# A change to a kernel

A Trainium2 kernel in Tile. Each change is traced through the code before it is run; then its result is given, and at the end why.

## The inputs

The reference program's inputs, by name, type and shape:

~~~text
L0_attn_x: float32 [1, 4096, 256]
L0_attn_Wq: float32 [256, 256]
L0_attn_bq: float32 [256]
L0_attn_Wk: float32 [256, 256]
L0_attn_bk: float32 [256]
L0_attn_Wv: float32 [256, 256]
L0_attn_bv: float32 [256]
L0_attn_Wo: float32 [256, 256]
L0_attn_bo: float32 [256]
L0_attn_dp_w1: float32 [256, 128]
L0_attn_dp_b1: float32 [128]
L0_attn_ln_g: float32 [128]
L0_attn_ln_b: float32 [128]
L0_attn_dp_w2: float32 [128, 1]
L0_attn_dp_b2: float32 [1]
L0_attn_g_w1: float32 [1, 16]
L0_attn_g_b1: float32 [16]
L0_attn_g_w2: float32 [16, 1]
L0_attn_g_b2: float32 [1]
L0_ffn_w_shared_in: float32 [256, 512]
L0_ffn_w_shared_out: float32 [256, 256]
L0_ffn_w1_shared: float32 [256, 512]
L0_ffn_w2: float32 [8, 256, 256]
L0_ffn_w_gate: float32 [256, 8]
L0_ffn_gate_bias: float32 [8]
L0_c: float32 [1, 256]
L0_wmod: float32 [256, 1536]
L1_attn_Wq: float32 [256, 256]
L1_attn_Wk: float32 [256, 256]
L1_attn_Wv: float32 [256, 256]
L1_attn_Wb: float32 [256, 4]
L1_attn_Wgamma: float32 [256, 4]
L1_attn_rot_logit: float32 [4]
L1_attn_conv_q: float32 [256, 4]
L1_attn_conv_k: float32 [256, 4]
L1_attn_conv_v: float32 [256, 4]
L1_attn_o_norm_w: float32 [64]
L1_attn_Wo: float32 [256, 256]
L1_attn_frac_conv_w: float32 [4, 256, 2]
L1_attn_frac_gate_w: float32 [256, 1]
L1_attn_frac_gate_b: float32 [1]
L1_attn_mixer_norm_w: float32 [256]
L1_ffn_weight_q: int8 [256, 256]
L1_ffn_weight_scale: float32 [256]
L1_ffn_bias: float32 [256]
L1_c: float32 [1, 256]
L1_wmod: float32 [256, 1536]
~~~

## The kernel

This version passes the check below. Parts that the changes do not touch are left out, as marked.

~~~python
from contextlib import ExitStack
import concourse.bass as bass
import concourse.tile as tile
from concourse import mybir
from concourse._compat import with_exitstack
F32 = mybir.dt.float32
F32R = mybir.dt.float32r
BF16 = mybir.dt.bfloat16
I8 = mybir.dt.int8
I32 = mybir.dt.int32
AF = mybir.ActivationFunctionType
ALU = mybir.AluOpType
AX = mybir.AxisListType
PSUM = bass.MemoryType.PSUM
P = 128
S = 4096
C = 256
NT = S // P
NB = S // 512
MASKED = -1e30
LN_EPS = 1e-5
V_N = 16 * 17 + 15
AHEAD = 4
HIGH = -4096
ROUND = 12582912.0
K_ID = 0
K_ONE = K_ID + P
K_RANK = K_ONE + 1
K_N = K_RANK + 8
C_QK = 0
C_KQ = C_QK + P
C_N = C_KQ + P
D_INC = 0
D_CH = D_INC + P
D_EYE = D_CH + 4
D_N = D_EYE + 16 * 32
LEAD = 26
RATE = 14 / 15
KEPT = 9
# ... lines 40 to 62 left out
class _Net:
    def __init__(self, ctx, tc, a, out):
        self.ctx, self.tc, self.nc, self.a, self.out = ctx, tc, tc.nc, a, out
        self.n = 0
    def t(self, pool, shape, tag, dt=F32, bufs=None):
        self.n += 1
        more = {} if bufs is None else {"bufs": bufs}
        return pool.tile(shape, dt, tag=tag, name=f"{tag}_{self.n}", **more)
    def rows(self, pool, vec, n, tag):
        t = self.t(pool, [P, n], tag)
        self.nc.sync.dma_start(out=t, in_=vec.partition_broadcast(P))
        return t
    def cols(self, pool, vec, n, tag):
        t = self.t(pool, [P, n], tag)
        self.nc.sync.dma_start(out=t, in_=vec.rearrange("(k p) -> p k", p=P))
        return t
    def weight(self, pool, w, n, tag):
        t = self.t(pool, [P, 2, n], tag)
        self.nc.sync.dma_start(out=t, in_=w.rearrange("(k p) n -> p k n", p=P))
        return t
    def power(self, pool, src, n, tag):
        r = self.t(pool, [P, n], tag)
        self.nc.gpsimd.tensor_tensor(r, src, self.mhalf[:, 0:n], ALU.pow)
        return r
    def normed(self, pool, srcs, width, tag):
        nc = self.nc
        st = self.t(pool, [P, 4, 6], tag + "st")
# ... lines 90 to 102 left out
    def transposed(self, psum, tag, src, outs, scale, bias):
        nc = self.nc
        for k in range(2):
            ps = self.t(psum, [P, 512], tag)
            for s in range(4):
                nc.tensor.transpose(
                    ps[:, s * P : (s + 1) * P], src[:, s, k * P : (k + 1) * P], self.ident
                )
            nc.scalar.activation(
                outs[k], ps, AF.Identity, bias=bias[:, k : k + 1], scale=scale[:, k : k + 1]
            )
    def mm(self, out, lhsT, rhs, start=True, skip=False):
        self.tc.keep_in_program_order(
            self.nc.tensor.matmul(out, lhsT, rhs, start=start, stop=True, skip_group_check=skip)
        )
    def setup(self):
        nc, a = self.nc, self.a
        self.const = cp = self.ctx.enter_context(self.tc.tile_pool(name="const", bufs=1))
        self.k = self.t(cp, [P, K_N], "k")
        nc.sync.dma_start(out=self.k, in_=a["const_k"])
        self.ident = self.k[:, K_ID : K_ID + P]
        self.identb = self.t(cp, [P, P], "identb", BF16)
# ... lines 125 to 127 left out
        with self.tc.tile_pool(name="modw", bufs=2) as wp, self.tc.tile_pool(
# ... lines 129 to 131 left out
    def modulation(self, layer, wp, pp):
# ... lines 133 to 142 left out
        ps = self.t(pp, [P, 8], "pc")
        for n, part in enumerate((0, 1, 3, 4)):
            for ch in range(2):
                for k in range(2):
                    nc.tensor.matmul(
                        ps[:, 2 * n + ch : 2 * n + ch + 1],
                        wm[:, k, part * C + ch * P : part * C + (ch + 1) * P],
                        sc[:, k : k + 1],
                        start=(k == 0),
                        stop=(k == 1),
                    )
        col = self.t(cp, [P, 8], f"col{layer}")
        nc.vector.tensor_copy(col, ps)
        for n, name in ((2, "ca"), (6, "cb")):
            nc.vector.tensor_scalar(col[:, n : n + 2], col[:, n : n + 2], 1.0, None, ALU.add)
        m["sa"], m["ca"], m["sb"], m["cb"] = (col[:, 2 * n : 2 * n + 2] for n in range(4))
        for part, name in ((2, "ga"), (5, "gb"), (3, "sbr"), (4, "cbr")):
            if layer == 0 and part in (3, 4):
                continue
            pr = self.t(pp, [P, C], "pr")
# ... lines 163 to 169 left out
            elif name == "cbr":
                nc.vector.tensor_scalar(row, pr, 1.0, None, ALU.add)
            else:
                g = self.t(wp, [P, C], "g")
                nc.vector.tensor_copy(g, pr)
# ... lines 175 to 177 left out
                ng = self.t(wp, [P, C], "ng")
                nc.vector.tensor_scalar(ng, g, -1.0, 0.25, ALU.mult, ALU.max)
                nc.vector.tensor_tensor(ng, ng, g, ALU.max)
                nc.vector.tensor_tensor(row, sign, ng, ALU.mult)
            m[name] = row
        return m
    def attention(self):
        nc, tc, a = self.nc, self.tc, self.a
        ap_ = self.ctx_attn
        self.vall = self.t(ap_, [P, NT, V_N], "vall")
        self.kts = [[self.t(ap_, [P, S], f"kt{i}{p}", F32R) for p in range(2)] for i in range(2)]
        for pair in self.kts:
            for kt in pair:
                nc.gpsimd.memset(kt.bitcast(F32), 1.0)
        nc.gpsimd.memset(self.vall, 1.0)
        dp = self.ctx.enter_context(tc.tile_pool(name="halves", bufs=1, space=bass.MemoryType.DRAM))
# ... lines 194 to 198 left out
        nc.gpsimd.dma_start(out=causal, in_=a["const_causal"])
        self.masks = []
        for at in (C_QK, C_KQ):
            four = self.t(wp, [P, 4, P], f"mask{at}", BF16)
            nc.vector.tensor_copy(four, causal[:, at : at + P].unsqueeze(1).to_broadcast([P, 4, P]))
            self.masks.append(four)
        self.mxs = [self.t(wp, [P, 4, 4, 2 + NB], f"mx{i}") for i in range(2)]
        for m in self.mxs:
            nc.gpsimd.memset(m, MASKED)
        with ExitStack() as c:
            e = c.enter_context
            self.qp = e(tc.tile_pool(name="q", bufs=AHEAD))
            self.pexp = e(tc.tile_pool(name="pexp", bufs=10))
            self.small = e(tc.tile_pool(name="asmall", bufs=2))
            self.ps_e = e(tc.tile_pool(name="ps_e", bufs=3, space=PSUM))
            self.ps_m = e(tc.tile_pool(name="ps_m", bufs=2, space=PSUM))
            self.ps_o = e(tc.tile_pool(name="ps_o", bufs=1, space=PSUM))
            self.interleave([(g, T if g % 2 == 0 else NB - 1 - T) for g in range(4) for T in range(NB)])
    def interleave(self, steps):
        halves = [2 * (4 * T + 3) for _, T in steps]
        start = [sum(halves[:k]) for k in range(len(steps) + 1)]
        order = []
        for k in range(len(steps)):
            order += [(k, False)] * 3 + ([(k - 1, True)] if k else []) + [(k, False)] * (halves[k] - 3)
        order.append((len(steps) - 1, True))
        need = [order.index((k, True)) + 1 for k in range(len(steps))]
        first = [order.index((k, False)) for k in range(len(steps))] + [len(order)]
        streams = {}
        self.q, done, due = {}, 0, 0.0
        def ahead(upto):
            nonlocal done
            while done < upto:
                k, _ = order[done]
                if k not in streams:
                    streams[k] = self.maxima(*steps[k], k)
                next(streams[k], None)
                done += 1
        self.load_keys(1)
        for k in range(AHEAD):
            self.load_queries(*steps[k])
        ahead(need[0])
        due, values, tail = float(done), None, None
        for i, (g, T) in enumerate(steps):
            if i and i + AHEAD - 1 < len(steps):
                self.load_queries(*steps[i + AHEAD - 1])
            if i in (9, 17):
                self.load_keys(g + 1)
            ahead(need[i])
            due = max(due, done)
            limit = first[min(i + AHEAD, len(steps))]
            main = self.weighted(g, T)
            for n in range(halves[i] // 2):
                for half in range(2):
                    made = next(main)
                    at = start[i] + 2 * n + half + 1
                    rates = [
                        (need[k] - due) / max(start[k] - 4 - at, 1)
                        for k in range(i + 1, min(i + AHEAD, len(steps)))
                    ]
                    due = min(due + max([0.0, *rates]), limit)
                    ahead(round(due))
                if tail is not None:
                    tail()
                    tail = None
                if values is not None:
                    tail = values()
                values = made
        tail = values()
        tail()
    def load_keys(self, g, b=None):
        cols = slice(0, S) if b is None else slice(512 * b, 512 * (b + 1))
        for h in range(4):
            pair, par = divmod(h, 2)
            r = 48 * (4 * g + h)
            self.nc.sync.dma_start(
                out=self.kts[g % 2][pair][64 * par : 64 * par + 48, cols].bitcast(F32),
                in_=self.kd[r : r + 48, cols],
            )
    def load_queries(self, g, T):
        cols = slice(512 * T, 512 * (T + 1))
        qs = [self.t(self.qp, [P, 512], f"q{pair}", F32R) for pair in range(2)]
        for h in range(4):
            pair, par = divmod(h, 2)
            r = 48 * (4 * g + h)
            self.nc.sync.dma_start(
                out=qs[pair][64 * par : 64 * par + 48, :].bitcast(F32), in_=self.qd[r : r + 48, cols]
            )
        self.q[g, T] = qs
    def attn_inputs(self):
        nc, tc, a = self.nc, self.tc, self.a
        m = self.mods[0]
        gate = self.t(self.ctx_attn, [P, NT], "gate")
        with tc.tile_pool(name="aw", bufs=1) as wp, tc.tile_pool(name="ain", bufs=2) as ip, tc.tile_pool(
            name="aps", bufs=8, space=PSUM
        ) as pp:
# ... lines 294 to 318 left out
            xs = a["L0_attn_x"].rearrange("o (n p) c -> p (o n) c", p=P)
            for b in range(NB):
                x4 = self.t(ip, [P, 4, C], "x4")
                nc.sync.dma_start(out=x4, in_=xs[:, 4 * b : 4 * b + 4, :])
                xn = self.normed(ip, [x4[:, s, :] for s in range(4)], C, "a")
                cols = slice(512 * b, 512 * (b + 1))
                hT = self.t(ip, [P, 2, 512], "hT")
                self.transposed(pp, "ps", xn, [hT[:, k, :] for k in range(2)], m["ca"], m["sa"])
# ... lines 327 to 329 left out
                ):
                    for ch in range(2):
                        ps = self.t(pp, [P, 512], "ps")
                        for k in range(2):
                            nc.tensor.matmul(
                                ps, w[:, k, ch * P : (ch + 1) * P], hT[:, k, :], start=(k == 0), stop=(k == 1)
                            )
                        full = self.t(ip, [P, 512], "full")
                        nc.scalar.activation(full, ps, AF.Identity, bias=bias[:, ch : ch + 1], scale=scale)
                        half = self.t(ip, [P, 2, 512], "half")
                        nc.vector.tensor_scalar(
                            half[:, 0, :].bitcast(I32), full.bitcast(I32), HIGH, None, ALU.bitwise_and
                        )
                        nc.gpsimd.tensor_tensor(half[:, 1, :], full, half[:, 0, :], ALU.subtract)
                        rows = dst[3 * P * ch : 3 * P * (ch + 1), cols].rearrange("(c i) n -> c i n", i=3)
                        for i, of in kinds:
                            nc.sync.dma_start(out=rows[:, i, :], in_=half[:, of, :])
                self.load_keys(0, b)
                for s2 in range(2):
                    ps = self.t(pp, [P, 2, C], "ps")
# ... lines 350 to 355 left out
                    for s in range(2):
                        nc.vector.tensor_tensor(
                            self.values(4 * b + 2 * s2 + s),
                            ps[:, s, :].rearrange("p (h d) -> p h d", d=16),
                            bv.rearrange("p (h d) -> p h d", d=16),
# ... lines 361 to 372 left out
                for s in range(4):
                    nc.tensor.transpose(pt[:, s * P : (s + 1) * P], hn[:, s, :], self.ident)
                gel = self.t(ip, [P, 512], "gel")
                nc.scalar.activation(gel, pt, AF.Gelu, bias=lnb, scale=lng)
                pd = self.t(pp, [16, 512], "ps")
                nc.tensor.matmul(pd, w2b, gel, start=True, stop=True)
                g16 = self.t(ip, [16, 512], "g16")
                nc.scalar.activation(g16, pd, AF.Gelu, bias=gbias, scale=gw1)
                pg = self.t(pp, [P, 4], "ps")
                for s in range(4):
                    nc.tensor.matmul(
                        pg[:, s : s + 1], g16[:, s * P : (s + 1) * P], gw2, start=True, stop=True
                    )
                nc.vector.tensor_copy(glog[:, 4 * b : 4 * b + 4], pg)
            nc.scalar.activation(gate, glog, AF.Tanh, bias=gb2)
            for n in range(NT):
                v = self.values(n)
                nc.gpsimd.tensor_scalar(v, v, gate[:, n : n + 1], 1.0, ALU.mult, ALU.mult)
    def values(self, n):
        return self.vall[:, n, 0 : 16 * 17].rearrange("p (h d) -> p h d", d=17)[:, :, 0:16]
    def maxima(self, g, T, k):
        nc = self.nc
        kts, qs = self.kts[g % 2], self.q[g, T]
        mx = self.mxs[k % 2]
        def logits(ps, pair, s, at, lo, w, masked=False):
            for par in range(2):
                rows = slice(64 * par, 64 * par + 48)
                self.mm(
                    ps[:, par, at : at + w],
                    qs[pair][rows, s * P : (s + 1) * P],
                    kts[pair][rows, lo : lo + w],
                    start=not masked,
                    skip=masked,
                )
        def largest(ps, pair, s, at, w, col):
            nc.vector.tensor_reduce(mx[:, 2 * pair : 2 * pair + 2, s, col], ps[:, :, at : at + w], AX.X, ALU.max)
        for pair in range(2):
            ps = self.t(self.ps_m, [P, 2, 512], "m")
            for par in range(2):
                self.mm(ps[:, par, :], self.identb, self.masks[0].rearrange("p s k -> p (s k)"), skip=True)
            for s in range(4):
                logits(ps, pair, s, P * s, 512 * T + P * s, P, masked=True)
            nc.vector.tensor_reduce(
                mx[:, 2 * pair : 2 * pair + 2, :, 0],
                ps.rearrange("p h (s k) -> p h s k", k=P),
                AX.X,
                ALU.max,
            )
            yield
            for group in ((1, 3), (2,)):
                ps = self.t(self.ps_m, [P, 2, 512], "m")
                at = 0
                for s in group:
                    logits(ps, pair, s, at, 512 * T, P * s)
                    at += P * s
                at = 0
                for s in group:
                    largest(ps, pair, s, at, P * s, 1)
                    at += P * s
                if T or (pair, group) != (1, (2,)):
                    yield
            for s in range(4):
                for ch in range(T):
                    ps = self.t(self.ps_m, [P, 2, 512], "m")
                    logits(ps, pair, s, 0, 512 * ch, 512)
                    largest(ps, pair, s, 0, 512, 2 + ch)
                    if (pair, s, ch) != (1, 3, T - 1):
                        yield
        nm = self.t(self.small, [P, 4, 4], "nm")
        nc.vector.tensor_reduce(nm, mx[:, :, :, 0 : 2 + T], AX.X, ALU.max, negate=True)
        pad = self.t(self.small, [P, 4, 4, 2], "pad")
        hi = pad[:, :, :, 0].rearrange("p s h -> p h s")
        nc.vector.tensor_scalar(hi.bitcast(I32), nm.bitcast(I32), HIGH, None, ALU.bitwise_and)
        nc.vector.tensor_tensor(pad[:, :, :, 1].rearrange("p s h -> p h s"), nm, hi, ALU.subtract)
        yield
        ps = self.t(self.ps_m, [P, 2, 512], "m")
        for s in range(4):
            self.mm(ps[0:8, 0, s * P : (s + 1) * P], pad[:, s].rearrange("p h z -> p (h z)"), self.ident)
        rows = self.t(self.small, [8, 512], "mrow")
        nc.scalar.copy(rows, ps[0:8, 0, :])
        for h in range(4):
            pair, par = divmod(h, 2)
            nc.sync.dma_start(
                out=qs[pair][64 * par + 48 : 64 * par + 50, :].bitcast(F32), in_=rows[2 * h : 2 * h + 2, :]
            )
        yield
    def weighted(self, g, T):
        nc = self.nc
        kts, qs = self.kts[g % 2], self.q.pop((g, T))
        po = self.t(self.ps_o, [P, 512], "o")
        units = [((j, 0, 512),) for j in range(4 * T)]
        units.append(tuple((4 * T + r, P * r, P) for r in range(4)))
        units.append(((4 * T, P, 384), (4 * T + 2, 384, P)))
        units.append(((4 * T + 1, 256, 256),))
        def times_values(n, es):
            at = 0
            for i, (j, lo, w) in enumerate(units[n]):
                for h in range(4):
                    head = 17 * (4 * g + h)
                    self.mm(
                        po[32 * h : 32 * h + 32, lo : lo + w],
                        self.vall[:, j, head : head + 32],
                        es[h][:, at : at + w],
                        start=(n == 0 and i == 0),
                        skip=True,
                    )
                at += w
            if n + 1 < len(units):
                return None
            ot = self.t(self.small, [P, 512], "ot")
            nc.scalar.copy(ot, po)
            return lambda: self.divided(g, T, ot)
        for n, unit in enumerate(units):
            masked = n == 4 * T
            width = sum(w for _, _, w in unit)
            es = []
            for pair in range(2):
                pss = [self.t(self.ps_e, [P, 512], "e") for par in range(2)]
                if masked:
                    for ps in pss:
                        self.mm(ps, self.identb, self.masks[1].rearrange("p s k -> p (s k)"), skip=True)
                at = 0
                for j, lo, w in unit:
                    for par in range(2):
                        rows = slice(64 * par, 64 * par + 50)
                        self.mm(
                            pss[par][:, at : at + w],
                            kts[pair][rows, j * P : (j + 1) * P],
                            qs[pair][rows, lo : lo + w],
                            start=not masked,
                            skip=masked,
                        )
                    at += w
                for ps in pss:
                    e = self.t(self.pexp, [P, 512], "e")
                    nc.scalar.activation(e[:, 0:width], ps[:, 0:width], AF.Exp)
                    es.append(e)
                yield lambda n=n, es=es: times_values(n, es)
    def divided(self, g, T, ot):
        nc = self.nc
        ps = self.t(self.ps_m, [P, 2, 512], "m")
        pt = ps[:, 0, :].rearrange("p (s h d) -> p s h d", h=4, d=32)
        for s in range(4):
            self.tc.keep_in_program_order(
                nc.tensor.transpose(pt[:, s].rearrange("p h d -> p (h d)"), ot[:, s * P : (s + 1) * P], self.ident)
            )
        rec = self.t(self.small, [P, 4, 4], "rec")
        nc.vector.reciprocal(rec, pt[:, :, :, 16])
        nc.vector.tensor_tensor(
            self.o[:, 4 * T : 4 * T + 4, 64 * g : 64 * (g + 1)].rearrange("p s (h d) -> p s h d", d=16),
            pt[:, :, :, 0:16],
            rec.unsqueeze(3).to_broadcast([P, 4, 4, 16]),
            ALU.mult,
        )
    def mixture(self):
        nc, tc = self.nc, self.tc
        with ExitStack() as c:
            e = c.enter_context
            self.mw = e(tc.tile_pool(name="mw", bufs=1))
            self.ms = e(tc.tile_pool(name="ms", bufs=2))
            self.pa = e(tc.tile_pool(name="mpa", bufs=4, space=PSUM))
            self.pb = e(tc.tile_pool(name="mpb", bufs=4, space=PSUM))
            self.mixture_weights()
            for f in self.before_experts(0):
                f()
            for b in range(NB):
                ahead = self.before_experts(b + 1) if b + 1 < NB else []
                slots = [0, 0, 1, 2, 3, 5, 7, 7, 9, 10, 10, 11, 12, 13, 14, 15, 16, 17]
                for n, f in enumerate(self.experts(b)):
                    f()
                    while ahead and slots[-len(ahead)] <= n:
                        ahead.pop(0)()
    def halves(self, full, high, low, ordered=True):
        nc = self.nc
        cut = self.t(self.ms, [P, 512], "cut")
        ins = nc.vector.tensor_scalar(cut.bitcast(I32), full.bitcast(I32), HIGH, None, ALU.bitwise_and)
        if ordered:
            self.dv(ins)
        nc.scalar.copy(high, cut)
        nc.gpsimd.tensor_tensor(low, full, cut, ALU.subtract)
    def mixture_weights(self):
        nc, a, wp = self.nc, self.a, self.mw
# ... lines 555 to 557 left out
        def load(b):
            nc.sync.dma_start(out=self.x[:, 4 * b : 4 * b + 4, :], in_=xs[:, 4 * b : 4 * b + 4, :])
# ... lines 560 to 570 left out
        for name, tag in (("L0_ffn_w_shared_in", "wsi"), ("L0_ffn_w1_shared", "w1s")):
# ... lines 572 to 574 left out
            for k in range(2):
                self.halves(full[:, k], t[:, 0, k], t[:, 1, k], ordered=False)
            w["in"].append(t)
        w["so"] = self.weight(wp, a["L0_ffn_w_shared_out"], C, "wso")
        nc.gpsimd.tensor_tensor(
# ... lines 580 to 583 left out
        for k in range(2):
            for e in range(0, 8, 2):
                es = slice(e, e + 2)
                full = self.t(self.ms, [P, 2, C], "w2f")
                nc.sync.dma_start(
                    out=full,
                    in_=a["L0_ffn_w2"][es, k * P : (k + 1) * P, :].rearrange("e p c -> p e c"),
                )
                nc.vector.tensor_tensor(full, full, gb2, ALU.mult)
# ... lines 593 to 596 left out
    def before_experts(self, b):
# ... lines 598 to 610 left out
        nm = self.t(sp, [P, 4], "nm")
        xn = self.t(sp, [P, 4, C], "xn", bufs=1)
        def biased(b):
            if b < NB:
                x4 = self.x[:, 4 * b : 4 * b + 4, :]
                nc.gpsimd.tensor_tensor(x4, x4, w["bo"].unsqueeze(1).to_broadcast([P, 4, C]), ALU.add)
        def attended(k):
            ps = self.t(self.pa, [P, 512], "a")
            for s in range(4):
                self.tp(ps[:, s * P : (s + 1) * P], self.o[:, 4 * b + s, k * P : (k + 1) * P], self.ident)
            nc.scalar.copy(oT[:, k, :], ps)
            if k == 0 and b == 0:
                biased(0)
        def projected(half):
            ps = self.t(self.pa, [P, 2, C], "a")
            for s2 in range(2):
                s = 2 * half + s2
                for k in range(2):
                    self.mma(ps[:, s2, :], oT[:, k, s * P : (s + 1) * P], w["o"][:, k, :], k, 2)
            xh = x4[:, 2 * half : 2 * half + 2, :]
            self.dv(nc.vector.tensor_tensor(xh, ps, xh, ALU.add))
            for s in (2 * half, 2 * half + 1):
                self.dv(nc.vector.bn_stats(st[:, s, :], x4[:, s, :]))
        def statistics():
            for s in range(4):
                self.dv(nc.vector.bn_aggr(mv[:, s, :], st[:, s, :]))
            ve = self.t(sp, [P, 4], "ve")
            self.dv(nc.vector.tensor_scalar(ve, mv[:, :, 1], LN_EPS, None, ALU.add))
            nc.gpsimd.tensor_tensor(rs, ve, self.mhalf[:, 0:4], ALU.pow)
            biased(b + 1)
        def applied():
            self.dv(nc.vector.scalar_tensor_tensor(nm, mv[:, :, 0], -1.0, rs, ALU.mult, ALU.mult))
            for s in range(4):
                nc.scalar.activation(
                    xn[:, s, :], x4[:, s, :], AF.Identity, bias=nm[:, s : s + 1], scale=rs[:, s : s + 1]
                )
        def by_channel(k):
            ps = self.t(self.pa, [P, 512], "a")
            for s in range(4):
                self.tp(ps[:, s * P : (s + 1) * P], xn[:, s, k * P : (k + 1) * P], self.ident)
            nc.scalar.activation(
                hT[:, k, :], ps, AF.Identity, bias=m["sb"][:, k : k + 1], scale=m["cb"][:, k : k + 1]
            )
            self.halves(hT[:, k], hs[:, 0, k], hs[:, 1, k])
        def wide(t):
            return t.unsqueeze(2).to_broadcast([P, 4, 8])
# ... lines 657 to 712 left out
        pieces = [
            lambda: attended(0),
            lambda: attended(1),
            lambda: projected(0),
            lambda: projected(1),
            statistics,
# ... lines 719 to 733 left out
        pieces = []
        def shared(x, rows):
            ps = self.t(self.pb, [P, C], "b")
            for k in range(2):
                self.mma(ps, hid0[:, k, rows], w["so"][:, k, :], k, 2)
            self.dv(nc.vector.tensor_tensor(x, ps, x, ALU.add))
# ... lines 740 to 761 left out
    def layer1(self):
        nc, tc, a = self.nc, self.tc, self.a
        with ExitStack() as c:
            e = c.enter_context
            self.wp = wp = e(tc.tile_pool(name="lw", bufs=1))
            self.sp = e(tc.tile_pool(name="ls", bufs=2))
            self.kept = e(tc.tile_pool(name="lk", bufs=KEPT))
            self.dp = e(tc.tile_pool(name="ld", bufs=2, space=bass.MemoryType.DRAM))
            self.pf = e(tc.tile_pool(name="lf", bufs=4, space=PSUM))
            self.pw = e(tc.tile_pool(name="lpw", bufs=1, space=PSUM))
# ... lines 772 to 783 left out
            def alone(b):
                while self.solved < b + 1:
                    next(front, None)
                    self.solving()
# ... lines 788 to 791 left out
            for at in back:
# ... lines 793 to 795 left out
                while ahead >= 1.0:
                    next(front, None)
                    ahead -= 1.0
    def stream(self, parts):
        waiting = []
        def later(n, f, quiet=False):
            waiting.append([n, f, quiet])
        def due(step):
            for w in waiting:
                w[0] -= step
            while any(w[0] <= 0 for w in waiting):
                w = next(w for w in waiting if w[0] <= 0)
                waiting.remove(w)
                w[1]()
                if not w[2]:
                    yield None
        for at in parts(later):
# ... lines 813 to 825 left out
        for src, lo, hi in (("Wb", 0, 4), ("Wgamma", 4, 8), ("frac_gate_w", 8, 9)):
# ... lines 827 to 867 left out
        for half in range(2):
# ... lines 869 to 909 left out
    def norm_block(self, b):
# ... lines 911 to 915 left out
        nm = self.t(sp, [P, 4], "nnm")
        def statistics(ss):
            for s in ss:
                self.dv(nc.vector.bn_stats(st[:, s, :], x4[:, s, :]))
            for s in ss:
                self.dv(nc.vector.bn_aggr(mv[:, s, :], st[:, s, :]))
        def roots():
            ve = self.t(sp, [P, 4], "nve")
            self.dv(nc.vector.tensor_scalar(ve, mv[:, :, 1], LN_EPS, None, ALU.add))
            nc.gpsimd.tensor_tensor(rs, ve, self.mhalf[:, 0:4], ALU.pow)
        def apply():
            self.dv(nc.vector.scalar_tensor_tensor(nm, mv[:, :, 0], -1.0, rs, ALU.mult, ALU.mult))
            self.xn = xn = self.t(sp, [P, 4, C], "nxn", bufs=1)
            for s in range(4):
                nc.scalar.activation(
                    xn[:, s, :], x4[:, s, :], AF.Identity, bias=nm[:, s : s + 1], scale=rs[:, s : s + 1]
                )
        return [lambda: statistics((0, 1)), lambda: statistics((2, 3)), roots, apply]
    def tp(self, out, src, ident):
        self.tc.keep_in_program_order(self.nc.tensor.transpose(out, src, ident))
    def dv(self, ins):
        self.tc.keep_in_program_order(ins)
    def mma(self, out, lhsT, rhs, k, n):
        self.tc.keep_in_program_order(
            self.nc.tensor.matmul(out, lhsT, rhs, start=(k == 0), stop=(k == n - 1))
        )
# ... lines 942 to 984 left out
        for par in range(2):
# ... lines 986 to 1035 left out
        def turned():
            t = self.t(sp, [P, 8, 64], "turned", bufs=1)
            self.dv(
                nc.vector.tensor_tensor(t[:, :, 0:32], by[0][:, :, :, 0], by[1][:, :, :, 1], ALU.subtract)
            )
            self.dv(nc.vector.tensor_tensor(t[:, :, 32:64], by[1][:, :, :, 0], by[0][:, :, :, 1], ALU.add))
            self.dv(nc.vector.tensor_tensor(rot8, rot8, t, ALU.add))
            kept["sq"] = t
            nc.scalar.activation(t, rot8, AF.Square)
# ... lines 1045 to 1062 left out
        for ch in range(2):
# ... lines 1064 to 1072 left out
        for ch in range(2):
# ... lines 1074 to 1091 left out
        def mixed():
            self.dv(nc.vector.scalar_tensor_tensor(mixer, mixer, rg, w["gmw"], ALU.mult, ALU.mult))
            x = self.x[:, 4 * b + s, :]
            nc.gpsimd.tensor_tensor(x, mixer, x, ALU.add)
# ... lines 1096 to 1102 left out
        ps = [self.t(self.pf, [P, 2, 2, P], "f") for _ in range(2)]
# ... lines 1104 to 1116 left out
    def products(self, n, later):
# ... lines 1118 to 1121 left out
        ps = [self.t(self.pf, [P, 2, P], "f") for _ in range(2)]
        for pair in range(2):
# ... lines 1124 to 1126 left out
        L = self.t(sp, [P, 4, P], "L", bufs=1)
        for par in range(2):
# ... lines 1129 to 1138 left out
    def solve(self, b, later):
        nc, sp, w, Ls = self.nc, self.sp, self.w, self.Ls
        T = self.t(sp, [P, 16, 32], "T", bufs=1)
        nc.scalar.copy(T.rearrange("p m r -> p (m r)"), w["masks"][:, D_EYE:])
        def column(j):
# ... lines 1144 to 1154 left out
            self.dv(nc.vector.tensor_tensor(below, below, step[:, 0:m, 0:n], ALU.subtract))
        def last():
            column(30)
            dU = self.t(self.dp, [4, 4, 4, 32, 32], "dU")
            for e in range(2):
                nc.sync.dma_start(
                    out=dU.rearrange("t c h (m e) r -> (t c h) m e r", e=2)[:, :, e, :],
                    in_=T[64 * e : 64 * e + 64],
                )
            for t in range(4):
                for c in range(4):
                    at = slice(32 * c, 32 * c + 32)
                    nc.sync.dma_start(
                        out=self.U[(4 * b + t) % 6][at, :, at], in_=dU[t, c].rearrange("h j r -> j h r")
                    )
            self.solved += 1
        def begin():
            self.columns = [lambda j=j: column(j) for j in range(30)] + [last]
        later(8, begin, quiet=True)
    def solving(self, n=2):
        for f in self.columns[:n]:
            f()
        self.columns = self.columns[n:]
# ... lines 1178 to 1198 left out
    def from_inverse(self, n):
        nc, kept = self.nc, self.tiles[n]
        U = self.U[n % 6]
        ps = self.t(self.pf, [P, 4, P], "f")
# ... lines 1203 to 1263 left out
        ps = [self.t(self.pf, [P, 2, P], "f") for _ in range(2)]
        for pair in range(2):
# ... lines 1266 to 1271 left out
        for par, ps in enumerate(ps):
# ... lines 1273 to 1318 left out
    def normed_outputs(self, n):
        nc, kept = self.nc, self.tiles[n]
        o = kept["o"]
        self.dv(
            nc.vector.tensor_tensor(
                o.rearrange("p (a b) d -> p b a d", b=2),
                kept.pop("po")[:, :, 0:128].rearrange("p b (a d) -> p b a d", d=64),
                kept.pop("ro").rearrange("p (a b) -> p b a", b=2).unsqueeze(3).to_broadcast([P, 2, 2, 64]),
                ALU.mult,
            )
        )
    def outputs_by_channel(self, n):
        nc, kept = self.nc, self.tiles[n]
        ps = self.t(self.pf, [P, 2, P], "f")
        for k in range(2):
            self.tp(ps[:, k, :], kept["o"][:, 2 * k : 2 * k + 2, :].rearrange("p h d -> p (h d)"), self.ident)
        oT = self.t(self.sp, [P, 2, P], "oT")
        nc.scalar.copy(oT, ps)
        kept["oT"] = oT
    def projected(self, n):
        kept = self.tiles[n]
        kept["px"] = ps = self.t(self.pf, [P, C], "f")
        for k in range(2):
            self.mma(ps, kept["oT"][:, k, :], self.w["o"][:, k, :], k, 2)
    def added(self, n):
        nc, sp, kept = self.nc, self.sp, self.tiles[n]
        x = self.x[:, n, :]
        self.dv(nc.vector.tensor_tensor(x, kept.pop("px"), x, ALU.add))
        st = self.t(sp, [P, 6], "yst")
        kept["mv"] = mv = self.t(sp, [P, 2], "ymv")
        self.dv(nc.vector.bn_stats(st, x))
        self.dv(nc.vector.bn_aggr(mv, st))
        ve = self.t(sp, [P, 1], "yve")
        nc.gpsimd.tensor_scalar(ve, mv[:, 1:2], LN_EPS, None, ALU.add)
        kept["rs"] = self.power(sp, ve, 1, "yrs")
    def moved(self, n):
        nc, sp, kept, m = self.nc, self.sp, self.tiles[n], self.mods[1]
        x = self.x[:, n, :]
        kept["y"] = y = self.t(sp, [P, C], "y", bufs=1)
        mean = kept.pop("mv")[:, 0:1]
        self.dv(nc.vector.scalar_tensor_tensor(y, x, mean, m["cbr"], ALU.subtract, ALU.mult))
        self.dv(nc.vector.scalar_tensor_tensor(y, y, kept.pop("rs"), m["sbr"], ALU.mult, ALU.add))
        nc.gpsimd.tensor_tensor(x, x, self.w["bgo"], ALU.add)
        am = self.t(sp, [P, 1], "am")
        self.dv(nc.vector.tensor_reduce(am, y, AX.X, ALU.max, apply_absolute_value=True))
        kept["xs"] = xs = self.t(sp, [P, 1], "xs", bufs=3)
        self.dv(nc.vector.tensor_scalar(xs, am, 1e-6, 1.0 / 127.0, ALU.max, ALU.mult))
    def rounded(self, n):
        nc, sp, kept = self.nc, self.sp, self.tiles[n]
        y = kept.pop("y")
        rq = self.t(sp, [P, 1], "rq")
        self.dv(nc.vector.reciprocal(rq, kept["xs"]))
        self.dv(nc.vector.tensor_scalar(y, y, rq, -128.0, ALU.mult, ALU.max))
        self.dv(nc.vector.tensor_scalar(y, y, 127.0, ROUND, ALU.min, ALU.add))
        kept["xq"] = xq = self.t(sp, [P, C], "xq", BF16)
        self.dv(nc.vector.tensor_scalar(xq, y, ROUND, None, ALU.subtract))
    def rounded_by_channel(self, n):
        nc, kept = self.nc, self.tiles[n]
        ps = self.t(self.pf, [P, 2, P], "f", BF16)
        for k in range(2):
            self.tp(ps[:, k, :], kept["xq"][:, k * P : (k + 1) * P], self.identb)
        kept["xT"] = xT = self.t(self.sp, [P, 2, P], "xT", BF16)
        nc.scalar.copy(xT, ps)
    def multiplied(self, n):
        kept = self.tiles[n]
        kept["pz"] = ps = self.t(self.pf, [P, C], "f")
        for k in range(2):
            self.mma(ps, kept["xT"][:, k, :], self.w["qT"][:, k, :], k, 2)
    def stored(self, n):
        nc, kept = self.nc, self.tiles.pop(n)
        x = self.x[:, n, :]
        z = self.t(self.sp, [P, C], "z", bufs=1)
        self.dv(
            nc.vector.scalar_tensor_tensor(z, kept["pz"], kept["xs"], self.w["wsg"], ALU.mult, ALU.mult)
        )
        nc.gpsimd.tensor_tensor(x, x, z, ALU.add)
        nc.sync.dma_start(out=self.out.rearrange("o (n p) c -> n p (o c)", p=P)[n], in_=x)
@with_exitstack
def two_layers(ctx: ExitStack, tc: tile.TileContext, a: dict, out: bass.AP):
    net = _Net(ctx, tc, a, out)
    net.setup()
    with tc.tile_pool(name="heads", bufs=1) as hp:
        net.o = net.t(hp, [P, NT, C], "o")
        with tc.tile_pool(name="attn", bufs=1) as ap_:
            net.ctx_attn = ap_
            net.attention()
        xp = ctx.enter_context(tc.tile_pool(name="x", bufs=1, side="right"))
        net.x = net.t(xp, [P, NT, C], "x")
        net.mixture()
    net.layer1()
_OUTS = [((1, S, C), "float32")]
def kernel(**inputs):
# ... lines 1411 to 1416 left out
    for name, v in given.items():
# ... lines 1418 to 1421 left out
        args[name] = nc.dram_tensor(
# ... lines 1423 to 1425 left out
    out = nc.dram_tensor("out_0_dram", shape, mybir.dt.from_np(_np.dtype(dtype)), kind="ExternalOutput").ap()
# ... lines 1427 to 1431 left out
~~~

## The check

Each version is built for the chip and then run in the instruction-level simulator with its race detector on. The run must end, and the outputs must be finite and agree with the reference within bounds. A version can fail by a data race, a semaphore race, a deadlock, NaN or inf, wrong values, a read of memory that it has not written, or a refusal by the build. The simulator fills memory that was never written with NaN and refuses most reads of bytes that still belong to an earlier tile. Tile gives a tile its slot at its first write; tiles of one tag take their slots in the order in which the code first writes them, while other ready work may be reordered; a deadlock over slots is found when the kernel is built.

## Change 1, to the kernel above

~~~diff
--- before.py
+++ after.py
@@ -213,7 +213,10 @@
             self.ps_e = e(tc.tile_pool(name="ps_e", bufs=3, space=PSUM))
             self.ps_m = e(tc.tile_pool(name="ps_m", bufs=2, space=PSUM))
             self.ps_o = e(tc.tile_pool(name="ps_o", bufs=1, space=PSUM))
-            self.interleave([(g, T if g % 2 == 0 else NB - 1 - T) for g in range(4) for T in range(NB)])
+            steps = [(0, T) for T in range(4)]
+            for g in range(3):
+                steps += [(g, 7), (g + 1, 0), (g, 6), (g + 1, 1), (g, 5), (g, 4), (g + 1, 2), (g + 1, 3)]
+            self.interleave(steps + [(3, T) for T in (7, 6, 5, 4)])
     def interleave(self, steps):
         halves = [2 * (4 * T + 3) for _, T in steps]
         start = [sum(halves[:k]) for k in range(len(steps) + 1)]
@@ -223,15 +226,18 @@
         order.append((len(steps) - 1, True))
         need = [order.index((k, True)) + 1 for k in range(len(steps))]
         first = [order.index((k, False)) for k in range(len(steps))] + [len(order)]
+        last = {g: max(i for i, step in enumerate(steps) if step[0] == g) for g, _ in steps}
+        lead = 4 + max(n - s for n, s in zip(need, start))
+        rate = len(order) / start[-1]
         streams = {}
-        self.q, done, due = {}, 0, 0.0
+        self.q, done = {}, 0
         def ahead(upto):
             nonlocal done
             while done < upto:
                 k, _ = order[done]
                 if k not in streams:
-                    streams[k] = self.maxima(*steps[k], k)
-                next(streams[k], None)
+                    streams[k] = iter(self.maxima(*steps[k], k))
+                next(streams[k])()
                 done += 1
         self.load_keys(1)
         for k in range(AHEAD):
@@ -241,30 +247,27 @@
         for i, (g, T) in enumerate(steps):
             if i and i + AHEAD - 1 < len(steps):
                 self.load_queries(*steps[i + AHEAD - 1])
-            if i in (9, 17):
-                self.load_keys(g + 1)
+            for of, at in last.items():
+                if at == i - 1 and of + 2 < 4:
+                    self.load_keys(of + 2)
             ahead(need[i])
             due = max(due, done)
             limit = first[min(i + AHEAD, len(steps))]
-            main = self.weighted(g, T)
-            for n in range(halves[i] // 2):
+            for n, (logits, made) in enumerate(self.weighted(g, T)):
                 for half in range(2):
-                    made = next(main)
+                    logits[half]()
                     at = start[i] + 2 * n + half + 1
-                    rates = [
-                        (need[k] - due) / max(start[k] - 4 - at, 1)
-                        for k in range(i + 1, min(i + AHEAD, len(steps)))
-                    ]
-                    due = min(due + max([0.0, *rates]), limit)
+                    soon = (need[i + 1] - due) / max(start[i + 1] - 4 - at, 1) if i + 1 < len(steps) else 0
+                    due = min(due + max(rate, min(2, at * rate + lead - due), soon), limit)
                     ahead(round(due))
-                if tail is not None:
-                    tail()
-                    tail = None
-                if values is not None:
-                    tail = values()
+                    if tail is not None and half == 1:
+                        tail()
+                        tail = None
+                    if values is not None:
+                        tail = values(half)
                 values = made
-        tail = values()
-        tail()
+        values(0)
+        values(1)()
     def load_keys(self, g, b=None):
         cols = slice(0, S) if b is None else slice(512 * b, 512 * (b + 1))
         for h in range(4):
@@ -394,68 +397,75 @@
         nc = self.nc
         kts, qs = self.kts[g % 2], self.q[g, T]
         mx = self.mxs[k % 2]
-        def logits(ps, pair, s, at, lo, w, masked=False):
-            for par in range(2):
-                rows = slice(64 * par, 64 * par + 48)
-                self.mm(
-                    ps[:, par, at : at + w],
-                    qs[pair][rows, s * P : (s + 1) * P],
-                    kts[pair][rows, lo : lo + w],
-                    start=not masked,
-                    skip=masked,
-                )
-        def largest(ps, pair, s, at, w, col):
-            nc.vector.tensor_reduce(mx[:, 2 * pair : 2 * pair + 2, s, col], ps[:, :, at : at + w], AX.X, ALU.max)
+        pieces = []
+        def add(pair, tiles, reduced, masked=False):
+            ps = []
+            def piece():
+                ps.append(self.t(self.ps_m, [P, 2, 512], "m"))
+                if masked:
+                    for par in range(2):
+                        self.mm(
+                            ps[0][:, par, :], self.identb, self.masks[0].rearrange("p s k -> p (s k)"), skip=True
+                        )
+                for s, at, lo, w in tiles:
+                    for par in range(2):
+                        rows = slice(64 * par, 64 * par + 48)
+                        self.mm(
+                            ps[0][:, par, at : at + w],
+                            qs[pair][rows, s * P : (s + 1) * P],
+                            kts[pair][rows, lo : lo + w],
+                            start=not masked,
+                            skip=masked,
+                        )
+                reduced(ps[0])
+            pieces.append(piece)
+        def largest(pair, s, at, w, col):
+            def reduced(ps):
+                nc.vector.tensor_reduce(
+                    mx[:, 2 * pair : 2 * pair + 2, s, col], ps[:, :, at : at + w], AX.X, ALU.max
+                )
+            return reduced
+        def diagonal(pair):
+            def reduced(ps):
+                nc.vector.tensor_reduce(
+                    mx[:, 2 * pair : 2 * pair + 2, :, 0],
+                    ps.rearrange("p h (s k) -> p h s k", k=P),
+                    AX.X,
+                    ALU.max,
+                )
+            return reduced
         for pair in range(2):
-            ps = self.t(self.ps_m, [P, 2, 512], "m")
-            for par in range(2):
-                self.mm(ps[:, par, :], self.identb, self.masks[0].rearrange("p s k -> p (s k)"), skip=True)
-            for s in range(4):
-                logits(ps, pair, s, P * s, 512 * T + P * s, P, masked=True)
-            nc.vector.tensor_reduce(
-                mx[:, 2 * pair : 2 * pair + 2, :, 0],
-                ps.rearrange("p h (s k) -> p h s k", k=P),
-                AX.X,
-                ALU.max,
-            )
-            yield
-            for group in ((1, 3), (2,)):
-                ps = self.t(self.ps_m, [P, 2, 512], "m")
-                at = 0
-                for s in group:
-                    logits(ps, pair, s, at, 512 * T, P * s)
-                    at += P * s
-                at = 0
-                for s in group:
-                    largest(ps, pair, s, at, P * s, 1)
-                    at += P * s
-                if T or (pair, group) != (1, (2,)):
-                    yield
+            add(pair, [(s, P * s, 512 * T + P * s, P) for s in range(4)], diagonal(pair), masked=True)
+            def both(ps, pair=pair):
+                largest(pair, 1, 0, P, 1)(ps)
+                largest(pair, 3, P, 3 * P, 1)(ps)
+            add(pair, [(1, 0, 512 * T, P), (3, P, 512 * T, 3 * P)], both)
+            add(pair, [(2, 0, 512 * T, 2 * P)], largest(pair, 2, 0, 2 * P, 1))
             for s in range(4):
                 for ch in range(T):
-                    ps = self.t(self.ps_m, [P, 2, 512], "m")
-                    logits(ps, pair, s, 0, 512 * ch, 512)
-                    largest(ps, pair, s, 0, 512, 2 + ch)
-                    if (pair, s, ch) != (1, 3, T - 1):
-                        yield
-        nm = self.t(self.small, [P, 4, 4], "nm")
-        nc.vector.tensor_reduce(nm, mx[:, :, :, 0 : 2 + T], AX.X, ALU.max, negate=True)
+                    add(pair, [(s, 0, 512 * ch, 512)], largest(pair, s, 0, 512, 2 + ch))
         pad = self.t(self.small, [P, 4, 4, 2], "pad")
-        hi = pad[:, :, :, 0].rearrange("p s h -> p h s")
-        nc.vector.tensor_scalar(hi.bitcast(I32), nm.bitcast(I32), HIGH, None, ALU.bitwise_and)
-        nc.vector.tensor_tensor(pad[:, :, :, 1].rearrange("p s h -> p h s"), nm, hi, ALU.subtract)
-        yield
-        ps = self.t(self.ps_m, [P, 2, 512], "m")
-        for s in range(4):
-            self.mm(ps[0:8, 0, s * P : (s + 1) * P], pad[:, s].rearrange("p h z -> p (h z)"), self.ident)
-        rows = self.t(self.small, [8, 512], "mrow")
-        nc.scalar.copy(rows, ps[0:8, 0, :])
-        for h in range(4):
-            pair, par = divmod(h, 2)
-            nc.sync.dma_start(
-                out=qs[pair][64 * par + 48 : 64 * par + 50, :].bitcast(F32), in_=rows[2 * h : 2 * h + 2, :]
-            )
-        yield
+        def halves():
+            nm = self.t(self.small, [P, 4, 4], "nm")
+            nc.vector.tensor_reduce(nm, mx[:, :, :, 0 : 2 + T], AX.X, ALU.max, negate=True)
+            hi = pad[:, :, :, 0].rearrange("p s h -> p h s")
+            nc.vector.tensor_scalar(hi.bitcast(I32), nm.bitcast(I32), HIGH, None, ALU.bitwise_and)
+            nc.vector.tensor_tensor(pad[:, :, :, 1].rearrange("p s h -> p h s"), nm, hi, ALU.subtract)
+        last = pieces[-1]
+        pieces[-1] = lambda: (last(), halves())
+        def queries():
+            ps = self.t(self.ps_m, [P, 2, 512], "m")
+            for s in range(4):
+                self.mm(ps[0:8, 0, s * P : (s + 1) * P], pad[:, s].rearrange("p h z -> p (h z)"), self.ident)
+            rows = self.t(self.small, [8, 512], "mrow")
+            nc.scalar.copy(rows, ps[0:8, 0, :])
+            for h in range(4):
+                pair, par = divmod(h, 2)
+                nc.sync.dma_start(
+                    out=qs[pair][64 * par + 48 : 64 * par + 50, :].bitcast(F32), in_=rows[2 * h : 2 * h + 2, :]
+                )
+        pieces.append(queries)
+        return pieces
     def weighted(self, g, T):
         nc = self.nc
         kts, qs = self.kts[g % 2], self.q.pop((g, T))
@@ -464,50 +474,58 @@
         units.append(tuple((4 * T + r, P * r, P) for r in range(4)))
         units.append(((4 * T, P, 384), (4 * T + 2, 384, P)))
         units.append(((4 * T + 1, 256, 256),))
-        def times_values(n, es):
-            at = 0
-            for i, (j, lo, w) in enumerate(units[n]):
+        def times_values(n, es, half):
+            parts, at = [], 0
+            for j, lo, w in units[n]:
+                parts.append((j, lo, w, at))
+                at += w
+            if len(parts) == 1:
+                j, lo, w, at = parts[0]
+                parts = [(j, lo, w // 2, at), (j, lo + w // 2, w // 2, at + w // 2)]
+            some = parts[: len(parts) // 2] if half == 0 else parts[len(parts) // 2 :]
+            for i, (j, lo, w, at) in enumerate(some):
                 for h in range(4):
                     head = 17 * (4 * g + h)
                     self.mm(
                         po[32 * h : 32 * h + 32, lo : lo + w],
                         self.vall[:, j, head : head + 32],
                         es[h][:, at : at + w],
-                        start=(n == 0 and i == 0),
+                        start=(n == 0 and i == 0 and half == 0),
                         skip=True,
                     )
-                at += w
-            if n + 1 < len(units):
+            if half == 0 or n + 1 < len(units):
                 return None
             ot = self.t(self.small, [P, 512], "ot")
             nc.scalar.copy(ot, po)
             return lambda: self.divided(g, T, ot)
-        for n, unit in enumerate(units):
+        def logits(n, es, pair):
             masked = n == 4 * T
-            width = sum(w for _, _, w in unit)
+            pss = [self.t(self.ps_e, [P, 512], "e") for _ in range(2)]
+            if masked:
+                for ps in pss:
+                    self.mm(ps, self.identb, self.masks[1].rearrange("p s k -> p (s k)"), skip=True)
+            at = 0
+            for j, lo, w in units[n]:
+                for par, ps in enumerate(pss):
+                    rows = slice(64 * par, 64 * par + 50)
+                    self.mm(
+                        ps[:, at : at + w],
+                        kts[pair][rows, j * P : (j + 1) * P],
+                        qs[pair][rows, lo : lo + w],
+                        start=not masked,
+                        skip=masked,
+                    )
+                at += w
+            for ps in pss:
+                e = self.t(self.pexp, [P, 512], "e")
+                nc.scalar.activation(e[:, 0:at], ps[:, 0:at], AF.Exp)
+                es.append(e)
+        for n in range(len(units)):
             es = []
-            for pair in range(2):
-                pss = [self.t(self.ps_e, [P, 512], "e") for par in range(2)]
-                if masked:
-                    for ps in pss:
-                        self.mm(ps, self.identb, self.masks[1].rearrange("p s k -> p (s k)"), skip=True)
-                at = 0
-                for j, lo, w in unit:
-                    for par in range(2):
-                        rows = slice(64 * par, 64 * par + 50)
-                        self.mm(
-                            pss[par][:, at : at + w],
-                            kts[pair][rows, j * P : (j + 1) * P],
-                            qs[pair][rows, lo : lo + w],
-                            start=not masked,
-                            skip=masked,
-                        )
-                    at += w
-                for ps in pss:
-                    e = self.t(self.pexp, [P, 512], "e")
-                    nc.scalar.activation(e[:, 0:width], ps[:, 0:width], AF.Exp)
-                    es.append(e)
-                yield lambda n=n, es=es: times_values(n, es)
+            yield (
+                [lambda n=n, es=es, pair=pair: logits(n, es, pair) for pair in range(2)],
+                lambda half, n=n, es=es: times_values(n, es, half),
+            )
     def divided(self, g, T, ot):
         nc = self.nc
         ps = self.t(self.ps_m, [P, 2, 512], "m")
~~~

### Trace

1. Hunks.
- Hunk 1: new `steps`, 32 pairs (g, T); touches `kts[g % 2]`, tags `q0`, `q1`, `mxs`.
- Hunk 2: adds `last`, `lead`, `rate`; `maxima` becomes a list of closures.
- Hunk 3: `load_keys` moves to the step after `last[of]`; new pacing of `due`; `values(half)` runs after each half; `tail` runs at half 1.
- Hunk 4: `maxima` as pieces; tags `m` (`ps_m`, 2 slots), `nm`, `pad`, `mrow`; `pad` is created before the pieces run.
- Hunk 5: `times_values` is split by `half`; `po` (`ps_o`, 1 slot) and its `start` flag; `logits` closure on `ps_e` (3 slots) and `pexp` (10 slots).
- Lines 194 to 198 (`kd`, `qd`, `wp`) are left out.

2. Coverage of steps. Indices 0-3: (0,0..3). 4-11: (0,7),(1,0),(0,6),(1,1),(0,5),(0,4),(1,2),(1,3). 12-19 are the same with g=1, 20-27 with g=2, and 28-31 are (3,7..4). Every (g,T) appears once. `last` = {0:9, 1:17, 2:25, 3:31}.

3. Key reloads. Is a key tile overwritten too early or read too early? `load_keys(2)` is traced at the top of i=10, into `kts[0]`. The last `logits` of group 0 belong to step 9 and are all traced inside step 9; the lagging `values` read `es`, `vall` and `po`, and no key tile. The first group-2 step is 13. In step 9, `limit = first[13]`, and `ahead` runs indices below `upto`, so no piece of stream 13 precedes the load. `load_keys(3)` comes at i=18, the first group-3 step is 21, and the limit in step 17 is `first[21]`. `of + 2 < 4` stops further loads. Rows 48-49 keep the memset 1.0. Both reloads sit between the last old reader and the first new one.

4. Piece count. `next(streams[k])()` has no default, so one call too many would raise. Per pair there are 3 + 4T pieces, so 6 + 8T, plus `queries`. `order` holds `halves[k]` = 8T + 6 False entries and one True entry per k. The totals match at 8T + 7, and the True entry is last and runs `queries`.

5. Queries and their slots. Stream k is created at `first[k]` and reads `self.q[g, T]`. In step i streams up to i+3 may start, and `load_queries(steps[i+3])` is traced at the top of step i; steps 0-3 are preloaded. `need[i]` lies inside stream i+1. The slot taken is that of step i-1, whose readers are all traced earlier. `self.q.pop` runs at the first `next` of `weighted`, after the stream has its reference. Rows 48-49 of `qs` are written by `queries` at `need[i] - 1`, before step i's `logits`.

6. Does `due` stay in range? `limit` is at most `len(order)` = 1088 + 32 = 1120, an integer, so `round(due)` never passes it. At the top of step i, `done` is at most max(`need[i]`, `first[i+3]`), below `first[i+4]`. No index error arises.

7. `pad` and `mxs`. `pad` of stream k is created at `first[k]`, before the `queries` of k-1 read theirs three pieces later. Its slot comes at the first write, in the last False piece of k, by which time `queries` of k-1 is traced. Two slots suffice. `mxs[k % 2]` is read by `halves` of k before stream k+1 starts. Column 1 for s=0 keeps `MASKED`; columns 0 to 1+T are otherwise rewritten. `both` reads offsets 0..128 and 128..512, as the old group (1,3) did.

8. Split `start` on `po`, T ≥ 1. Unit 0 is (0,0,512), split into columns 0..256 and 256..512. Half 0, i=0, has `start` true for each h and writes `po[32h:32h+32, 0:256]`. The Trainium skill, PSUM — Partial Sum Buffer, states that a first matmul clears the written-bits of the whole bank in the quadrants it writes, and that a later matmul without the flag overwrites where the bit is clear. So each h clears quadrant h over all 512 columns. Half 1 has `start` false, finds columns 256..512 clear and overwrites. Unit 1 onward accumulates. The page warns of a second flag in the same bank and quadrant: between the halves only `ps_e` and `ps_m` tiles take flags, and those are other banks. `skip=True` is passed on these matmuls.

9. T = 0. Unit 0 has four parts of width 128. Half 0 takes r=0 (`start`, columns 0..128) and r=1; half 1 takes r=2,3; each later part overwrites cleared columns. Unit 1: half 0 is (0,128,384) at 0, half 1 is (2,384,128) at 384. Unit 2, (1,256,256), splits into lo 256, at 0 and lo 384, at 128, each 128 wide. `e[:, 0:at]` covers 512, 512 and 256 columns, so every `es` read is written. All four `es` exist, since `values` is the previous unit's.

10. Does `po` need two slots at a step boundary? At step i+1, n=0: `values(0)` and `values(1)` finish step i's last unit, and the latter traces `nc.scalar.copy(ot, po)` and returns the tail. The new `po` is first written at n=1, half 0, after that copy. One slot is enough, and Tile makes the write wait for the release.

11. Is the tail lost or run twice? It is set at n=0, half 1, after the `half == 1` test. At n=1, half 0 the test fails, and then `if values is not None: tail = values(half)` executes. `values(0)` returns None through `if half == 0 or ...: return None`, so `tail` is overwritten with None. At n=1, half 1 `tail is not None` is false. `divided` of step i is never traced. This holds for steps 0 to 30: at each following n=1, `values` is unit 0's closure and is not None. Only `values(1)()` after the loop calls `divided(3, 4, ot)`.

12. Consequence. Among the printed lines `divided` is the only writer of `self.o` before the mixture, and `net.o` is a fresh tile. Only `o[:, 16:20, 192:256]` is written. `attended(0)` for b=0 transposes `self.o[:, s, 0:128]`, which nothing wrote. The tile has its slot through the one write, in pool `heads`, opened after `modw` closed. The bytes read are therefore either never written or left by an earlier `modw` tile; the pool's placement cannot be formed from the printed lines. Leftover bytes give a refused read; fresh bytes give NaN through the transpose.

13. Unread `ot` tiles. Each has one writer and no reader, and is released after the write, so no slot cycle forms. `pexp` holds at most 4 old plus 4 new tiles, within 10, and `ps_e` tiles are freed by their Exp.

14. Weighing. Steps 3 to 10 close; no space grows. The dropped tail of step 11 is certain on every schedule, and the first fault is the mixture's read of `self.o` regions that no instruction wrote. `heads` is allocated right after the weight pool frees its space, so stale bytes are likely. The forecast is a read of unwritten memory, with NaN as the second possibility.

Verdict before the run: it reads memory that it has not written, or goes out of bounds (chance of passing: 2 in 100).

### Result

The version produced NaN or inf.

~~~text
NonfiniteError: a_6476_23371 has 3072 nan elements, 4.6875%
~~~

## Trying a fix

Step 11 found this fault. The 3072 NaN among 65536 elements fit a 128 by 512 tile of tag `a`, likely in `attended`, fed from unwritten `self.o`. They equal 24 channels of 128 tokens, so leftover finite bytes likely supply the rest. The pending `tail` must survive `values(0)`.

~~~diff
--- before.py
+++ after.py
@@ -265,5 +265,5 @@
                         tail = None
                     if values is not None:
-                        tail = values(half)
+                        tail = values(half) or tail
                 values = made
         values(0)
~~~

The closure returned at n=0, half 1 now survives the None of n=1, half 0, and runs once at n=1, half 1, then is cleared. Every (g, T) thus writes its part of `self.o`. The 31 restored `divided` calls bring back tiles of tags `m` and `rec` and a reader of each `ot`; two slots suffice, since at most two `ot` tiles live together. A fault hidden behind the NaN remains the main risk. Chance of passing: 88 in 100.

The patched version passed the check.

The run confirms that keeping the closure suffices for the check; the patched version was not run on a chip. The patch cures the fault, adds no order beyond what `divided` needs and gives up no part of the change. By the code, dropping the test `half == 1` would also do, since `tail()` would then run before `values(0)`; that was not run. "They equal 24 channels of 128 tokens" is only one factoring: 6 by 512 fits too, so the layout of the NaN is a guess at unprinted placement.

## Why change 1 failed

The deciding rule comes from the code: `times_values` returns None on `if half == 0 or n + 1 < len(units)`, and the loop assigns `tail = values(half)` whatever it returns. In the passing kernel `tail()` stood directly before `tail = values()`, once per n, so it always ran first. A chip would be harmed too (not run): the code leaves 31 of 32 blocks of the attention output uncomputed.

The trace in hindsight. Step 11 decided it, followed in step 12 to the read of unwritten `self.o`; the fault surfaced as NaN, which step 14 ranked second. Step 12 is false in "Leftover bytes give a refused read": no refusal was reported, though most of the named tile's elements were finite and so likely leftovers. Step 14's "stale bytes are likely" was a guess on unprinted placement; the finite share fits it, but the NaN stopped the run. The patched version keeps the lines of steps 3 to 10 and the `pexp` and `ps_e` counts of step 13, and its pass shows no fault in those lines, in the simulator only. The bound `first[i+4]` of step 6 holds up to step 28; from step 29 on `min` makes the limit `len(order)`, which `done` may reach, without harm. Its `ot` tiles are read, so the claim of step 13 on unread `ot` tiles rests on the failing version, which built without a deadlock over slots.

To carry over. When a loop holds a deferred closure in a variable, follow that variable through each trip, and check that no assignment, of None or of anything else, overwrites it before the line that runs it.
